# A change to a kernel

A Trainium2 kernel in raw Bass. Each change is traced through the code before it is run; then its result is given, and at the end why.

## The inputs

From the reference program:

~~~python
kernel_name = 'mk_decoder_postln_d1_seqx_r2_2adac8'
~~~

The reference program's inputs, by name, type and shape:

~~~text
x: float32 [16, 224, 512]
ctx_1024: float32 [16, 750, 512]
L0_attn_ln_gamma: float32 [512]
L0_attn_ln_beta: float32 [512]
L0_attn_w_qkv: float32 [512, 3072]
L0_attn_w_out: float32 [1024, 512]
L0_attn_log_temp: float32 [1]
L0_xattn_Wq: float32 [512, 512]
L0_xattn_bq: float32 [512]
L0_xattn_Wk: float32 [512, 512]
L0_xattn_bk: float32 [512]
L0_xattn_Wv: float32 [512, 512]
L0_xattn_bv: float32 [512]
L0_xattn_We: float32 [512, 512]
L0_xattn_be: float32 [512]
L0_ffn_ln1_weight: float32 [512]
L0_ffn_ln1_bias: float32 [512]
L0_ffn_ln2_weight: float32 [512]
L0_ffn_ln2_bias: float32 [512]
L0_ffn_qkv_weight: float32 [768, 512]
L0_ffn_proj_weight: float32 [512, 512]
L0_ffn_router_weight: float32 [512, 8]
L0_ffn_moe_w1: float32 [8, 512, 1024]
L0_ffn_moe_w2: float32 [8, 1024, 512]
~~~

## The kernel

This version passes the check below. Parts that the changes do not touch are left out, as marked.

~~~python
import math
from contextlib import ExitStack, contextmanager
import concourse.bass as bass
from concourse import mybir
F32 = mybir.dt.float32
BF16 = mybir.dt.bfloat16
I32 = mybir.dt.int32
U32 = mybir.dt.uint32
I16 = mybir.dt.int16
U8 = mybir.dt.uint8
ALU = mybir.AluOpType
ACT = mybir.ActivationFunctionType
# ... lines 13 to 15 left out
SBUF = 200 * 1024
SBUF_12 = 205 * 1024
SIZE = {F32: 4, I32: 4, U32: 4, BF16: 2, I16: 2, U8: 1}
P = 128
NB, NS, D = 16, 224, 512
T = NB * NS
TT = T // P
# ... lines 23 to 29 left out
ARENA_3 = 4 * 1024
BT = 3
ROW = D + 8
EPS = 1e-5
LG = 4
# ... lines 35 to 59 left out
    def __init__(self, eng, sem, base=0):
        self.eng, self.sem, self.base, self.n = eng, sem, base, 0
# ... lines 62 to 73 left out
def decoder_kernel(nc, a, out):
    V, S, G, PE = nc.vector, nc.scalar, nc.gpsimd, nc.tensor
    ctx = ExitStack()
    phase = Phases(nc)
    with ctx:
        arenas = []
        def open_arena(name, size, st):
            arenas.append((own(name, [P, size // 4], F32, st), {"low": 0, "high": size}))
            st.callback(arenas.pop)
        def own(name, shape, dt=F32, st=ctx, side="left"):
            return st.enter_context(nc.sbuf_tensor(name, shape, dt, side=side))
        def sb(name, shape, dt=F32, st=ctx, side="low"):
            arena, ends = arenas[-1]
            words = -(-math.prod(shape[1:]) * SIZE[dt] // 32) * 8
            was = ends[side]
            at = was if side == "low" else was - 4 * words
            ends[side] = at + 4 * words if side == "low" else at
            now = ends[side]
            assert ends["low"] <= ends["high"], (name, ends)
            def release():
                assert ends[side] == now, f"{name} is not the last buffer"
                ends[side] = was
            st.callback(release)
            used = math.prod(shape[1:]) * SIZE[dt] // 4
            flat = arena[0:shape[0], at // 4:at // 4 + used].bitcast(dt)
            if len(shape) == 2:
                return flat
            letters = "abcd"[:len(shape) - 1]
            sizes = dict(zip(letters, shape[1:]))
            return flat.rearrange(f"p ({' '.join(letters)}) -> p {' '.join(letters)}", **sizes)
# ... lines 104 to 115 left out
        ident = own("ident", [P, P])
# ... lines 117 to 129 left out
        psum = ps("psum", [P, 8, D])
# ... lines 131 to 150 left out
        def absolute_scale(name, partials, unit, factors, before=None):
# ... lines 152 to 238 left out
        IO = IN1 // P
# ... lines 240 to 250 left out
        LX = ExitStack()
        X = sb("x_rows", [P, TT, D], F32, LX, "high")
        stat = sb("ln_stat", [P, TT, 8], F32, LX, "high")
        with ExitStack() as st:
# ... lines 255 to 259 left out
            lv = sb("weight_levels", [P, 2, IO * D], I16, st)
            pieces = sb("ln_parts_of_rows", [P, TT, 6], F32, st)
            maxima = sb("maxima_by_partition", [P, 2, 8], F32, st)
            steps = sb("scale_steps_of_two", [P, 4, 2], F32, st)
# ... lines 264 to 398 left out
        with ExitStack() as st:
            lv = sb("h_levels", [P, 2, D], I16, st)
            hb = sb("h_ints", [P, 2, D], BF16, st)
            zeros = sb("zeros", [P, ROW], F32, st)
            with phase("hq", "z", "zd", "hl", "hb", "tr", "tm", "mm", "mt") as (block, (
# ... lines 404 to 435 left out
                def _(act):
                    def ints(n):
# ... lines 438 to 482 left out
        with ExitStack() as st:
# ... lines 484 to 486 left out
            lv = sb("qk_levels", [P, 2, 2, D], I16, st)
# ... lines 488 to 895 left out
        with ExitStack() as st:
            oq = sb("out_levels_T", [P, IN1 // P, T], BF16, st)
            lv = sb("out_levels", [P, IN1 // P, LG * P], I16, st)
            with phase("ow", "lv", "oq", "mm", "yk", "x") as (block, (levelled, oq_ready, mm_done, y_kept, x_in)):
# ... lines 900 to 913 left out
                def _(dve):
# ... lines 915 to 917 left out
                    for c in range(NCH1):
# ... lines 919 to 923 left out
                        V.tensor_copy(oq[:, :, rows], lv[:, :, :]).then_inc(oq_ready, 1)
# ... lines 925 to 955 left out
        with ExitStack() as st:
# ... lines 957 to 961 left out
            W = {n: sb(f"W{n}", [P, KC, D], F32, st) for n in "qkv"}
            with phase("yl", "yl", "xy", "ch", "var", "std", "rdy", "nrm", "o", "w", "e", "hi", "be") as (block, (
# ... lines 964 to 967 left out
                def _(sp):
                    for n in "qkv":
                        sp.dma_start(W[n][:, :, :], a["L0_xattn_W" + n].rearrange("(k p) n -> p k n", p=P)).then_inc(w_in, 16)
# ... lines 971 to 975 left out
                    for i in range(NCH1):
                        sp.wait_ge(normed, i + 1)
                        sp.dma_start(rows_of_x(x1_d, i), x_chunk(i)).then_inc(rows_out, 16)
                    sp.wait_ge(rows_out, 16 * NCH1)
# ... lines 980 to 986 left out
                def _(pool):
                    G.memset(nmx[:, :, :, :], 0.0)
                    G.memset(onesb[:, :], 1.0)
                    for i, n in enumerate("qkv"):
                        pool.wait_ge(high, i + 1)
                        G.tensor_tensor(Wl[n][:, :, :], W[n][:, :, :], Wh[n][:, :, :].bitcast(F32), ALU.subtract)
                @block.vector
                def _(dve):
                    ch = Chain(dve, chs)
                    def scales(i):
                        at = stat[:, chunk(i), :]
                        dve.wait_ge(std_done, i + 1)
# ... lines 999 to 1003 left out
                    for i in range(NCH1):
# ... lines 1005 to 1013 left out
                        V.tensor_scalar(stat[:, chunk(i), 4], stat[:, chunk(i), 7], col("eps"), -0.5, ALU.add, ALU.mult).then_inc(var_done, 1)
                        if i >= 1:
                            scales(i - 1)
                    dve.wait_ge(var_done, NCH1)
# ... lines 1018 to 1021 left out
                def _(act):
# ... lines 1023 to 1033 left out
                    for i in range(NCH1):
                        act.wait_ge(var_done, i + 1)
                        S.activation(stat[:, chunk(i), 1], stat[:, chunk(i), 7], ACT.Sqrt, bias=col("eps"), scale=1.0).then_inc(std_done, 1)
# ... lines 1037 to 1040 left out
                        if i >= NCH1 - 3:
                            n = "qkv"[i - (NCH1 - 3)]
                            act.wait_ge(w_in, 16 * 3)
                            S.copy(Wh[n][:, :, :], W[n][:, :, :]).then_inc(high, 1)
# ... lines 1045 to 1080 left out
        C, Q, K, VV, O, M = "ctx", "q", "k", "v", "out", "max"
# ... lines 1082 to 1113 left out
        def bank(unit):
            return DENSE_BANKS[ORDER.index(unit) % NDB]
# ... lines 1116 to 1131 left out
        with phase("x2", "c", "x", "y0", "y1", "yb", "cmm", "chi", "clo", "qmm", "qhi", "qmv", "kmm", "khi", "kmv", "vmm", "vmv", "rmm", "rfr", "nmx", "tmm", "tmv",
# ... lines 1133 to 1160 left out
            def _(sp):
# ... lines 1162 to 1168 left out
                def store(b, u):
                    sp.wait_ge(o_read, b * NO2 + NO2)
# ... lines 1171 to 1192 left out
            def _(pool):
                with pool.Fori(0, NB // 2) as pair:
                    for u in range(2):
                        b = pair * 2 + u
                        for g in range(NG2):
                            n = b * NG2 + g
                            for t, r in ((0, 0), (TP - 1, 1)):
                                pool.wait_ge(exp_done, n * TP + (t + 1))
                                pool.wait_ge(sum_mm, n * ROUNDS + (r + 1))
                                G.tensor_tensor(some_exps[:, r, :, :], prob[:, t, :, 0:NS], prob[:, t, :, NS:2 * NS], ALU.add).then_inc(paired, 1)
                                if g == 0 and r == 0:
                                    pool.wait_ge(y_in[u], y_count(b, u))
                                    G.tensor_tensor(y2[:, u, :, :], y2[:, u, :, :], be[:, :].unsqueeze(1).broadcast_to([HALF, 2, D]), ALU.add).then_inc(y_ready, 1)
                                if r == 0:
                                    pool.wait_ge(exp_done, n * TP + 2)
# ... lines 1208 to 1212 left out
            def _(pe):
# ... lines 1214 to 1219 left out
                def unit(kind, i, at, b, u):
# ... lines 1221 to 1253 left out
                    else:
# ... lines 1255 to 1258 left out
                        last.then_inc(o_mm, 1)
                def emptied(kind, i, b):
# ... lines 1261 to 1270 left out
                    else:
                        pe.wait_ge(o_read, b * NO2 + (i + 1))
# ... lines 1273 to 1282 left out
                def row_max(g, i):
# ... lines 1284 to 1289 left out
                    last.then_inc(r_mm, 1)
                def scores(g, t):
# ... lines 1292 to 1301 left out
                    last.then_inc(s_mm, 1)
                def values(u, g, t):
# ... lines 1304 to 1309 left out
                    last.then_inc(av_mm, 1)
# ... lines 1311 to 1316 left out
                def body(b, u, first, last):
                    b_next, b_before = b + 1, b - 1 if not first else None
                    for g in range(NG2):
# ... lines 1320 to 1325 left out
                        def next_max(i):
# ... lines 1327 to 1332 left out
                            else:
                                pe.wait_ge(exp_done, n * TP + i)
                            row_max(g_r, i)
                        def next_scores(t):
# ... lines 1337 to 1340 left out
                            else:
                                pe.wait_ge(exp_done, n * TP + t)
# ... lines 1343 to 1345 left out
                        def values_and_sums():
# ... lines 1347 to 1349 left out
                            for t in range(TP):
                                pe.wait_ge(exp_done, n * TP + (t + 1))
# ... lines 1352 to 1386 left out
            def _(act):
                def unit(kind, i, at, b, u):
                    if kind == M:
                        act.wait_ge(t_mm, b * NG2 + (i + 1))
                        S.copy(mxT[:, :], psum[:, at, :].bitcast(BF16)[:, 0:NS]).then_inc(t_moved, 1)
# ... lines 1392 to 1402 left out
                    elif kind == VV:
                        act.wait_ge(v_mm, b * NV2 + (i + 1))
                        S.copy(vR[:, u, i // 2, i % 2 * DV2:(i % 2 + 1) * DV2], psum[0:MC, at, 0:DV2]).then_inc(v_moved, 1)
                def body(b, u, first, last):
                    for g in range(NG2):
# ... lines 1408 to 1414 left out
                        for t in range(TP):
                            act.wait_ge(s_mm, n * TP + (t + 1))
                            act.wait_ge(av_mm, n * TP + (t + 1))
                            act.wait_ge(paired, n * ADDS + (1, 3, 4)[t])
                            S.activation(prob[:, t, :, :], score_psum(MC, 2 * NS), ACT.Exp, scale=SCALE2).then_inc(exp_done, 1)
# ... lines 1420 to 1427 left out
            def _(dve):
                PER = 4
                def unit(kind, i, at, b, u):
# ... lines 1431 to 1435 left out
                    elif kind == Q:
                        dve.wait_ge(q_high, b * NG2 + (i + 1))
                        V.scalar_tensor_tensor(qT_l[:, i, :], psum[:, at, 0:NS], bias[:, 0, i:i + 1], qT_h[:, i, :].bitcast(F32),
                                               ALU.add, ALU.subtract).then_inc(q_moved, 1)
                    elif kind == K:
                        dve.wait_ge(k_high, b * (2 * NG2) + (i + 1))
                        V.scalar_tensor_tensor(k_place(kT_l, i), psum[:, at, 0:HC], bias[:, 1, i // 2:i // 2 + 1], k_place(kT_h, i).bitcast(F32),
                                               ALU.add, ALU.subtract).then_inc(k_moved, 1)
                    elif kind == O:
                        if i == 0:
                            dve.wait_ge(y_ready, b + 1)
                        dve.wait_ge(o_mm, b * NO2 + (i + 1))
                        to = y2[:, u, i // 2, i % 2 * DV2:(i % 2 + 1) * DV2]
                        V.tensor_tensor(to, psum[0:HALF, at, 0:DV2], to, ALU.add).then_inc(o_read, 1)
                def reduce_max(m, i):
                    dve.wait_ge(r_mm, m * 4 + (i + 1))
                    return V.tensor_reduce(rmx[:, i // 2, i % 2, :], score_psum(HALF, HC), axis=AX.X, op=ALU.max).then_inc(r_free, 1)
                def combine(m, ch):
# ... lines 1454 to 1456 left out
                    V.scalar_tensor_tensor(nmx[:, :, :, 1], mm2[:, :, :], -1.0, nmx[:, :, :, 0], ALU.mult, ALU.subtract).then_inc(nmx_ready, 1)
# ... lines 1458 to 1489 left out
                def first():
                    dve.sem_inc(av_mm, TP)
# ... lines 1492 to 1507 left out
        open_arena("arena_3", ARENA_3, L3)
# ... lines 1509 to 1512 left out
        logit = sb("logits", [P, TT, E], F32, L3)
        top = sb("top_logits", [P, TT, 2], F32, L3)
        arg = sb("top_experts", [P, TT, 2], F32, L3)
        row_of_slot = sb("row_of_slot_by_tile", [P, E * TILES], I32, L3)
        expert_no = sb("expert_number", [P, 1], F32, L3)
# ... lines 1518 to 1524 stand in the diff
        RING = 4
        h1_row = sb("h1_then_token_experts_shares", [P, TT, ROW], F32, L3a, "high")
        h1, about = h1_row[:, :, 0:D], h1_row[:, :, D:ROW]
        h1_table = h1_d[1:1 + T, :].rearrange("(p g) d -> p g d", p=P)
        earlier_p = sb("ones_where_row_before", [P, P], F32, L3a)
        router = sb("router", [P, KC, E], F32, L3a)
# ... lines 1531 to 1535 left out
        with ExitStack() as st:
            amask = sb("minus_infinity_where_masked", [P, QR], F32, st)
            wb1 = sb("ln1_weight_bias", [P, 2, D], F32, st)
# ... lines 1539 to 1544 left out
            rst3 = sb("inverse_deviations", [P, NG3 + 3, 3, LG], F32, st)
            step3 = sb("newton_step", [P, 3, LG], F32, st)
            m8 = sb("top8", [P, LG, 8], F32, st)
            i8 = sb("top8_index", [P, LG, 8], U32, st)
            mx3 = sb("row_max", [P, LG * H3], F32, st)
            sum3 = sb("row_sum", [P, LG * H3], F32, st)
            inv3 = sb("inverse_row_sum", [P, LG * H3], F32, st)
# ... lines 1552 to 1565 stand in the diff
            xT2 = xT2.rearrange("p (t k n) -> p t k n", t=LG, k=KC)
            flat = work[:, :, :].rearrange("p a b -> p (a b)")
# ... lines 1568 to 1581 stand in the diff
                def projections(g):
                    return [("X", g, t) for t in range(LG)] + [("Q", g, j) for j in range(QH)] + [("K", g, 0), ("V", g, 0)]
                def routed(g):
                    return [("R", g, t) for t in range(LG)] + [("L", g, 0)]
                units += projections(0) + [("W", 0, n) for n in range(WQ, WN)]
                for g in range(NG3):
                    units += projections(g + 1) if g + 1 < NG3 else []
                    units += routed(g - 1) if g >= 1 else []
                    units += [("O", g, t) for t in range(LG)]
                units += routed(NG3 - 1)
# ... lines 1592 to 1597 stand in the diff
                def _(sp):
                    load_by_rows(sp, xr[:, 0, :, :], r2_d, 0, LG, x_in[0])
                    sp.dma_start(prj_r, a["L0_ffn_proj_weight"].rearrange("(t p) n -> p t n", p=P)).then_inc(p_in, 16)
                    for g in range(1, RING):
                        load_by_rows(sp, xr[:, g, :, :], r2_d, g * LG, LG, x_in[g])
# ... lines 1603 to 1605 left out
                    def store_h1(g):
                        sp.wait_ge(hn_ready, g + 1)
                        sp.dma_start(h1_table[:, g * LG:(g + 1) * LG, 0:D], h1[:, g * LG:(g + 1) * LG, :]).then_inc(h1_out, 16)
                    for g in range(NG3):
                        if g >= 1:
                            store_h1(g - 1)
                        sp.wait_ge(base_done, g * LG + LG)
                        sp.dma_start(base_rows[:, g * LG:(g + 1) * LG, :], xr[:, g % RING, :, :]).then_inc(rows_out, 16)
                        if g + RING < NG3:
                            sp.wait_ge(rows_out, 16 * (g + 1))
                            load_by_rows(sp, xr[:, g % RING, :, :], r2_d, (g + RING) * LG, LG, x_in[g % RING])
                    store_h1(NG3 - 1)
                    sp.wait_ge(rows_out, 16 * NG3)
                    sp.wait_ge(h1_out, 16 * NG3)
                @block.gpsimd
                def _(pool):
# ... lines 1622 to 1624 left out
                    for t in range(KC):
                        done = G.tensor_copy(prj_p[:, t], prj_r[:, t, :].rearrange("p (c j d) -> p j c d", c=KV, j=QH))
                    done.then_inc(prj_ready, 1)
                    for g in range(NG3):
                        for t in range(LG):
                            pool.wait_ge(o_read, g * LG + (t + 1))
                            G.tensor_tensor(xr[:, g % RING, t, :], xr[:, g % RING, t, :], raw[:, t, :], ALU.add).then_inc(base_done, 1)
# ... lines 1632 to 1639 stand in the diff
                            pe.wait_ge(q_moved, g * QH + (i + 1))
                        elif kind == "K":
                            pe.wait_ge(k_moved, g + 1)
                        elif kind == "V":
                            pe.wait_ge(v_moved, g + 1)
                        elif kind == "R":
                            pe.wait_ge(r_moved, g * LG + (i + 1))
                        elif kind == "L":
                            pe.wait_ge(l_moved, g + 1)
                        else:
                            pe.wait_ge(o_read, g * LG + (i + 1))
# ... lines 1651 to 1653 left out
                    def weights(n):
# ... lines 1655 to 1660 left out
                        for k in range(KC):
                            if n < 8:
                                last = PE.transpose(to[:, k * 96:(k + 1) * 96], qkv_r[:, n, k * P:(k + 1) * P], ident[0:96, 0:96])
                            else:
                                last = PE.transpose(to[:, k * P:(k + 1) * P], prj_p[:, n - 8, k].rearrange("p c d -> p (c d)"), ident[:, :])
                        last.then_inc(w_mm, 1)
                    def project(g):
                        pe.wait_ge(ln_ready, g + 1)
# ... lines 1669 to 1678 stand in the diff
                                last = PE.matmul(bank("Q", g, j), wq3[:, k, j, :], lnT[:, k, :], start=(k == 0), stop=(k == KC - 1))
                            last.then_inc(q_mm, 1)
                        bank_free("K", g, 0)
                        for k in range(KC):
                            last = PE.matmul(bank("K", g, 0), wk3[:, k, :], lnT[:, k, :], start=(k == 0), stop=(k == KC - 1))
                        last.then_inc(k_mm, 1)
                        bank_free("V", g, 0)
                        for t in range(LG):
                            for k in range(KC):
                                last = PE.matmul(bank("V", g, 0)[:, t * P:(t + 1) * P], lnT[:, k, t * P:(t + 1) * P], wv3[:, k, :],
                                                 start=(k == 0), stop=(k == KC - 1))
                        last.then_inc(v_mm, 1)
                    def scores(g):
# ... lines 1692 to 1698 stand in the diff
                                    rows = slice(t * P + r * QR, t * P + (r + 1) * QR)
                                    d = slice(c * DH3, (c + 1) * DH3)
                                    last = PE.matmul(psum[r * QR:(r + 1) * QR, c, t * P:(t + 1) * P], k3[d, rows], q3[d, :, rows], start=True, stop=True)
                        last.then_inc(s_mm, 1)
                    def values(g):
                        pe.wait_ge(et_ready, g + 1)
                        pe.wait_ge(v_moved, g + 1)
                        for t in range(LG):
                            for c in range(KV):
                                for r in range(4):
                                    keys = slice(r * QR, (r + 1) * QR)
                                    d = slice(c * DH3, (c + 1) * DH3)
                                    at = (c * LG + t) * P
                                    last = PE.matmul(psum[d, r, t * P:(t + 1) * P], v3[keys, g % 2, t, d], score[keys, at:at + P], start=True, stop=True)
                        last.then_inc(av_mm, 1)
                    def route(g):
                        pe.wait_ge(hn_ready, g + 1)
                        for t in range(LG):
                            bank_free("R", g, t)
                            for k in range(KC):
                                last = PE.transpose(bank("R", g, t)[:, k * P:(k + 1) * P], h1[:, g * LG + t, k * P:(k + 1) * P], ident[:, :])
                            last.then_inc(r_mm, 1)
                        bank_free("L", g, 0)
                        pe.wait_ge(wb2_in, 16 * 3)
                        for t in range(LG):
                            pe.wait_ge(r_moved, g * LG + (t + 1))
                            for k in range(KC):
# ... lines 1726 to 1736 stand in the diff
                    project(0)
                    for n in range(WQ, WN):
                        weights(n)
                    for g in range(NG3):
                        scores(g)
# ... lines 1742 to 1749 left out
                def _(act):
                    for j, n in enumerate(("weight", "bias")):
                        act.dma_start(wb1[:, j, :], a["L0_ffn_ln1_" + n].partition_broadcast(P)).then_inc(wb_in, 16)
                    act.dma_start(qkv_r, a["L0_ffn_qkv_weight"].rearrange("(t p) n -> p t n", p=96)).then_inc(w_in, 16)
                    def weights(n):
                        act.wait_ge(w_mm, n + 1)
                        from_ = bank("W", 0, n)
                        if n < 8:
                            from_ = from_[:, 0:KC * 96].rearrange("p (k j d) -> p k j d", k=KC, j=3)
                            d = slice(n // 2 * DH3, (n // 2 + 1) * DH3)
                            if n % 2 == 0:
                                done = S.copy(wq3[:, :, 0:3, d], from_)
                            else:
# ... lines 1763 to 1771 stand in the diff
                        S.activation(dev3[:, n, lo:hi, :], var3[:, n, lo:hi, :], ACT.Sqrt).then_inc(std_done, 1)
                    def project(g):
                        for t in range(LG):
                            act.wait_ge(xt_mm, g * LG + (t + 1))
                            if g >= 1:
                                act.wait_ge(v_mm, g)
                            S.copy(lnT[:, :, t * P:(t + 1) * P], bank("X", g, t).rearrange("p (k n) -> p k n", k=KC)).then_inc(xt_moved, 1)
                    def queries_keys_values(g):
                        for j in range(QH):
                            act.wait_ge(q_mm, g * QH + (j + 1))
                            if g >= 1:
                                act.wait_ge(s_mm, g)
                            S.copy(q3[:, j, :], bank("Q", g, j)).then_inc(q_moved, 1)
                        act.wait_ge(k_mm, g + 1)
                        S.copy(k3[:, :], bank("K", g, 0)).then_inc(k_moved, 1)
                        act.wait_ge(v_mm, g + 1)
                        if g >= 2:
                            act.wait_ge(av_mm, g - 1)
                        S.copy(v3[:, g % 2, :, :], bank("V", g, 0).rearrange("p (t n) -> p t n", t=LG)).then_inc(v_moved, 1)
                    def exps(g):
                        act.wait_ge(s_ready, g + 1)
                        S.activation(expo, expo, ACT.Exp).then_inc(exp_done, 1)
                    def attended(g):
# ... lines 1795 to 1803 stand in the diff
                            if g >= 1:
                                act.wait_ge(l_mm, g)
                            S.copy(xT2[:, t, :, :], bank("R", g, t).rearrange("p (k n) -> p k n", k=KC)).then_inc(r_moved, 1)
                        act.wait_ge(l_mm, g + 1)
                        S.copy(logit[:, g * LG:(g + 1) * LG, :], bank("L", g, 0)[:, 0:LG * E].rearrange("p (t e) -> p t e", t=LG)).then_inc(l_moved, 1)
                    deviations(0)
                    for n in range(WQ):
# ... lines 1811 to 1814 left out
                    for n in range(WQ, WN):
# ... lines 1816 to 1829 left out
                def _(dve):
# ... lines 1831 to 1844 left out
                    def base_variances(g):
                        dve.wait_ge(x_in[g % RING], 16 * NJ * (g // RING + 1))
# ... lines 1847 to 1861 left out
                    def inverse(n):
                        lo, hi = columns(n)
                        dve.wait_ge(std_done, n + 1)
                        v, y, s = var3[:, n, lo:hi, :], rst3[:, n, lo:hi, :], step3[:, lo:hi, :]
# ... lines 1866 to 1869 left out
                        ch.link(V.tensor_tensor(y, y, s, ALU.mult))
                    def normed(g):
                        if g == 0:
                            dve.wait_ge(wb_in, 32)
                        for t in range(LG):
# ... lines 1875 to 1886 stand in the diff
                            dve.wait_ge(av_mm, g)
                        ch.link(V.scalar_tensor_tensor(score.rearrange("p (x q) -> p x q", q=QR), psum[:, 0:4, :].rearrange("p c (x q) -> p (c x) q", q=QR),
                                                       SCALE3, amask[:, :].unsqueeze(1).broadcast_to([P, LG * H3, QR]), ALU.mult, ALU.add))
                        ch.link(V.transpose(expo, score))
                        rows = expo.rearrange("p (x k) -> p x k", k=QR)
                        ch.link(V.tensor_reduce(mx3[:, :], rows, axis=AX.X, op=ALU.max))
                        V.tensor_tensor(rows, rows, mx3[:, :].unsqueeze(2).broadcast_to([P, LG * H3, QR]), ALU.subtract).then_inc(s_ready, 1)
                    def probabilities(g):
                        dve.wait_ge(exp_done, g + 1)
                        rows = expo.rearrange("p (x k) -> p x k", k=QR)
                        ch.link(V.tensor_reduce(sum3[:, :], rows, axis=AX.X, op=ALU.add))
# ... lines 1898 to 1903 stand in the diff
                            if g >= 1:
                                dve.wait_ge(base_done, (g - 1) * LG + (t + 1))
                            V.tensor_tensor(raw[:, t, :], bank("O", g, t), xr[:, g % RING, t, :], ALU.add).then_inc(o_read, 1)
                            dve.wait_ge(o_read, g * LG + (t + 1))
                            done = V.bn_stats(parts3[:, 1, t, :], raw[:, t, :])
                        ch.link(done)
                    def ln2_centred(g):
                        if g == 0:
                            dve.wait_ge(wb2_in, 16 * 3)
                        for t in range(LG):
                            done = V.scalar_tensor_tensor(h1[:, g * LG + t, :], raw[:, t, :], mh3[:, g, t, 0:1], wb2[:, 0, :], ALU.subtract, ALU.mult)
                        ch.link(done)
                    def ln2_scaled(g):
                        for t in range(LG):
                            done = V.scalar_tensor_tensor(h1[:, g * LG + t, :], h1[:, g * LG + t, :], rst3[:, g + 3, 2, t:t + 1], wb2[:, 1, :], ALU.mult, ALU.add)
                        done.then_inc(hn_ready, 1)
                    base_variances(0)
                    dve.sem_inc(var_done, 1)
# ... lines 1922 to 1924 left out
                    dve.sem_inc(var_done, 1)
# ... lines 1926 to 1929 left out
                    def two_largest(g):
                        dve.wait_ge(l_moved, g + 1)
                        tiles = range(g * LG, (g + 1) * LG)
                        for t in tiles:
                            done = V.max(m8[:, t % LG, :], logit[:, t, :])
                        ch.link(done)
                        for t in tiles:
                            done = V.max_index(i8[:, t % LG, :], m8[:, t % LG, :], logit[:, t, :])
# ... lines 1938 to 1943 stand in the diff
                        dve.sem_inc(var_done, 1)
                        shifted(g)
                        inverse(g + 2)
                        if g >= 1:
                            ln2_centred(g - 1)
# ... lines 1949 to 1954 stand in the diff
                            base_variances(g + 3)
                        if g >= 2:
                            two_largest(g - 2)
                        residual(g)
                    ln2_variances(NG3 - 1)
                    dve.sem_inc(var_done, 1)
# ... lines 1961 to 1965 left out
        with ExitStack() as st:
# ... lines 1967 to 1995 left out
            with phase("sl", "id", "df", "ex", "ch", "ready", "mm", "w", "st", "hot", "tb") as (block, (
                    ids_done, diff, exp2_done, chs, counted, ranked, written, about_out, hot, table_done)):
                @block.sync
                def _(sp):
                    sp.wait_ge(written, 1)
                    sp.dma_start(h1_table[:, :, D:ROW], about).then_inc(about_out, 16)
                    sp.wait_ge(about_out, 16)
                @block.gpsimd
                def _(pool):
                    G.iota(e_id[:, :], [[1, E]], base=0, channel_multiplier=0, allow_small_or_imprecise_dtypes=True).then_inc(ids_done, 1)
                    G.iota(tok[:, :], [[1, TT]], base=1, channel_multiplier=TT, allow_small_or_imprecise_dtypes=True).then_inc(ids_done, 1)
# ... lines 2007 to 2015 left out
                def _(pe):
                    pe.wait_ge(counted, 1)
                    PE.matmul(psum[:, 0, 0:E], earlier_p[:, :], total[:, :], start=True, stop=True).then_inc(ranked, 1)
# ... lines 2019 to 2025 left out
                def _(dve):
                    ch = Chain(dve, chs)
                    V.tensor_tensor(e2[:, 0, :], top[:, :, 1], top[:, :, 0], ALU.subtract).then_inc(diff, 1)
# ... lines 2029 to 2047 left out
                    from_, to = sums_a, sums_b
                    for back in (1, 2, 4, 8, 16):
                        ch.link(V.tensor_tensor(to[:, FRONT:, :], from_[:, FRONT:, :], from_[:, FRONT - back:FRONT + TT - back, :], ALU.add))
                        from_, to = to, from_
# ... lines 2052 to 2111 left out
        with phase("mo", "w1", "w2", "h1", "h2", "r1", "r2", "g0", "g1", "tm", "th", "tr", "fm", "ge", "gh", "gr",
# ... lines 2113 to 2228 left out
            def _(act):
                def high_w1(e):
# ... lines 2231 to 2233 left out
                    for k in range(KC):
                        S.copy(w1h[:, k, :], w1[:, k, :]).then_inc(w1_high, 1)
                def high_w2(e):
                    act.wait_ge(w2_in, e * 16 + 16)
                    act.wait_ge(y_mm, e * (BLOCKS * BT) + BT)
                    for k in range(KC):
                        S.copy(w2h[:, 2 * k:2 * k + 2, :], w2[:, 2 * k:2 * k + 2, :]).then_inc(w2_high, 1)
                def high_x(q, b):
                    if not (isinstance(b, int) and b == 0):
                        act.wait_ge(f_mm, b * NF)
                    for t in range(BT):
                        act.wait_ge(t_mm, b * BT + (t + 1 + BT))
                        S.copy(xTh[:, :, x_cols(q, t)], x_psum(t, tile_rows(q, t))).then_inc(xT_high, 1)
                def body(e, v, q, b, u, more):
# ... lines 2248 to 2250 left out
                    for f in range(NF):
# ... lines 2252 to 2257 left out
                        S.copy(gTh[:, f, 0:n], gT[:, f % 2, 0:n]).then_inc(g_high, 1)
# ... lines 2259 to 2268 left out
            def _(dve):
                def rest_w1(e):
                    for k in range(KC):
                        dve.wait_ge(w1_high, e * KC + k + 1)
                        V.tensor_tensor(w1l[:, k, :], w1[:, k, :], w1h[:, k, :].bitcast(F32), ALU.subtract).then_inc(w1_rest, 1)
                def rest_w2(e):
                    for k in range(KC):
                        dve.wait_ge(w2_high, e * KC + k + 1)
                        V.tensor_tensor(w2l[:, 2 * k:2 * k + 2, :], w2[:, 2 * k:2 * k + 2, :], w2h[:, 2 * k:2 * k + 2, :].bitcast(F32),
                                        ALU.subtract).then_inc(w2_rest, 1)
                def rest_x(q, b):
                    for t in range(BT):
                        dve.wait_ge(xT_high, BT * b + t + 1)
                        cols = x_cols(q, t)
                        V.tensor_tensor(xTl[:, :, cols], x_psum(t, tile_rows(q, t)), xTh[:, :, cols].bitcast(F32), ALU.subtract).then_inc(xT_rest, 1)
# ... lines 2284 to 2298 left out
                def body(e, v, q, b, u, more):
# ... lines 2300 to 2302 left out
                    for f in range(NF):
                        dve.wait_ge(g_high, b * NF + f + 1)
                        V.tensor_tensor(gTl[:, f, 0:n], gT[:, f % 2, 0:n], gTh[:, f, 0:n].bitcast(F32), ALU.subtract).then_inc(g_rest, 1)
# ... lines 2306 to 2325 left out
        with ExitStack() as st:
# ... lines 2327 to 2331 left out
            with phase("cb", "ch", "var", "std", "rdy", "nrm", "o", *[f"x{i}" for i in range(NCH)]) as (block, (
# ... lines 2333 to 2336 left out
                def _(sp):
                    for i in range(NCH):
                        sp.dma_start(xf[:, chunk(i), :], base_rows[:, chunk(i), :]).then_inc(x_in[i], 16)
                    for i in range(NCH):
                        sp.wait_ge(normed, i + 1)
                        for j in range(NJ):
                            sp.dma_start(by_rows(out_d, i * LG, LG)[j], xf[j * NB:(j + 1) * NB, chunk(i), :]).then_inc(rows_out, 16)
                    sp.wait_ge(rows_out, 16 * NCH * NJ)
                @block.vector
                def _(dve):
                    ch = Chain(dve, chs)
                    def scales(i):
                        at = fstat[:, chunk(i), :]
                        dve.wait_ge(std_done, i + 1)
# ... lines 2351 to 2355 left out
                    for i in range(NCH):
# ... lines 2357 to 2364 left out
                        V.tensor_scalar(fstat[:, chunk(i), 4], fstat[:, chunk(i), 7], col("eps"), -0.5, ALU.add, ALU.mult).then_inc(var_done, 1)
                        if i >= 1:
                            scales(i - 1)
                    dve.wait_ge(var_done, NCH)
                    scales(NCH - 1)
                @block.scalar
                def _(act):
# ... lines 2372 to 2376 left out
                    for i in range(NCH):
                        act.wait_ge(var_done, i + 1)
                        S.activation(fstat[:, chunk(i), 1], fstat[:, chunk(i), 7], ACT.Sqrt, bias=col("eps"), scale=1.0).then_inc(std_done, 1)
# ... lines 2380 to 2396 left out
~~~

## The check

Each version is built for the chip and then run in the instruction-level simulator with its race detector on. The run must end, and the outputs must be finite and agree with the reference within bounds. A version can fail by a data race, a semaphore race, a deadlock, NaN or inf, wrong values, a read of memory that it has not written, or a refusal by the build. The simulator fills memory that was never written with NaN and refuses most reads of bytes that still belong to an earlier tile. The race detector takes semaphore waits and drains, with what follows from them, as order. Queue order serves between TensorE's matmuls and transposes, except in the row-tile case below; on another engine it does not order a compute instruction's write after an earlier compute instruction's read, whatever the distance. It also counts as data races, when nothing orders them, two engines on one PSUM bank and 32-partition quadrant, reads included; two matmuls from different row tiles of one tiling mode into one bank and quadrant; and two Pool instructions in which different Q7 cores both read or both write the same 16 partitions, the cores being counted from each operand's start partition. A wait on an engine's compute instruction covers its earlier compute instructions. Most reads of SBUF or PSUM bytes last written under another tensor's name are refused, padding included.

## Change 1, to the kernel above

~~~diff
--- before.py
+++ after.py
@@ -1518,7 +1518,9 @@
         spare_row = sb("row_of_empty_slot_plus_one", [P, BT], F32, L3)
         share = sb("shares", [P, TT, 2], F32, L3)
         L3a = ExitStack()
-        open_arena("arena_3_attn", SBUF - ARENA_3, L3a)
+        ao_h, ao_l = (own("attn_T_" + n, [P, LG, 4, P], F32R, L3a) for n in ("high", "rest"))
+        wp_h, wp_l = (own("w_proj_T_" + n, [P, 4, D], F32R, L3a) for n in ("high", "rest"))
+        open_arena("arena_3_attn", SBUF_12 - ARENA_3 - 32 * 1024, L3a)
         NG3 = TT // LG
         QH = H3 // KV
         QR = P // KV
@@ -1552,14 +1554,11 @@
             wq3 = sb("w_q_T", [P, KC, QH, P], F32, st)
             wk3 = sb("w_k_T", [P, KC, P], F32, st)
             wv3 = sb("w_v_T", [P, KC, P], F32, st)
-            wp3 = sb("w_proj_T", [P, QH, D], F32, st)
             xr = sb("x_rows_then_base", [P, RING, LG, D], F32, st)
-            lnx = sb("ln1_rows", [P, LG, D], F32, st)
             lnT = sb("ln1_T", [P, KC, LG * P], F32, st)
             q3 = sb("q_T", [P, QH, LG * P], F32, st)
             k3 = sb("k_T", [P, LG * P], F32, st)
             v3 = sb("v_rows", [P, 2, LG, P], F32, st)
-            aoT = sb("attn_T", [P, LG, QH, P], F32, st)
             work = sb("weight_rows_then_scores", [P, 4, 4 * D], F32, st)
             score, expo, raw, xT2 = (work[:, i, :] for i in range(4))
             raw = raw.rearrange("p (t d) -> p t d", t=LG)
@@ -1568,14 +1567,16 @@
             qkv_r = flat[0:96, 0:8 * D].rearrange("p (t d) -> p t d", t=8)
             prj_r = work[:, 2, :].rearrange("p (t d) -> p t d", t=KC)
             prj_p = work[:, 3, :].rearrange("p (t j c d) -> p t j c d", t=KC, j=QH, c=KV)
-            ints = aoT[:, :, :, :].rearrange("p t j n -> p (t j) n")
+            ints = h1_row.rearrange("p t r -> p (t r)")[:, TT * ROW - 12 * P:].rearrange("p (i n) -> p i n", n=P)
+            def ln1_rows(g):
+                return h1[:, g * LG:(g + 1) * LG, :]
             ids = ints[:, 0:5, :].bitcast(I32)
             idf, rank_f = ints[:, 5:10, :], ints[:, 10:12, :]
             with phase("a3", "w", "pr", "wb", "w2", "io", "pp", "wm", "wv", *[f"x{i}" for i in range(RING)], "ln", "xm", "xv", "qm", "qv", "km", "kv", "vm", "vv",
-                       "sm", "sr", "ex", "et", "am", "av", "om", "or", "bd", "hn", "rm", "rv", "lm", "lv", "var", "std", "o", "ho", "ch", "cs") as (block, (
+                       "sm", "sr", "ex", "et", "am", "om", "or", "bd", "hn", "rm", "rv", "lm", "lv", "var", "std", "o", "ho", "ch", "cs", "ah", "ar", "wh", "wr") as (block, (
                     w_in, p_in, wb_in, wb2_in, iota_done, prj_ready, w_mm, w_moved, xi0, xi1, xi2, xi3, ln_ready, xt_mm, xt_moved, q_mm, q_moved, k_mm, k_moved, v_mm, v_moved,
-                    s_mm, s_ready, exp_done, et_ready, av_mm, ao_moved, o_mm, o_read, base_done, hn_ready, r_mm, r_moved, l_mm, l_moved,
-                    var_done, std_done, rows_out, h1_out, chs, steps)):
+                    s_mm, s_ready, exp_done, et_ready, av_mm, o_mm, o_read, base_done, hn_ready, r_mm, r_moved, l_mm, l_moved,
+                    var_done, std_done, rows_out, h1_out, chs, steps, ao_high, ao_rest, wp_high, wp_rest)):
                 x_in = (xi0, xi1, xi2, xi3)
                 WQ, WN = 8, 12
                 units = [("W", 0, n) for n in range(WQ)]
@@ -1592,6 +1593,10 @@
                 place = {u: n for n, u in enumerate(units)}
                 def bank(*u):
                     return psum[:, 4 + place[u] % 4, :]
+                def attended_psum(r):
+                    return psum[:, r, :].rearrange("p (t j q) -> p t j q", t=LG, j=QH)
+                def key_rows(tile, r):
+                    return tile[:, :, :, r * QR:(r + 1) * QR]
                 def columns(n):
                     return (0 if n < NG3 else 2, 3 if n >= 3 else 2)
                 @block.sync
@@ -1632,8 +1637,10 @@
                 @block.tensor
                 def _(pe):
                     def emptied(kind, g, i):
-                        if kind == "W":
+                        if kind == "W" and i < WQ:
                             pe.wait_ge(w_moved, i + 1)
+                        elif kind == "W":
+                            pe.wait_ge(wp_rest, i - WQ + 1)
                         elif kind == "X":
                             pe.wait_ge(xt_moved, g * LG + (i + 1))
                         elif kind == "Q":
@@ -1669,10 +1676,10 @@
                         for t in range(LG):
                             bank_free("X", g, t)
                             for k in range(KC):
-                                last = PE.transpose(bank("X", g, t)[:, k * P:(k + 1) * P], lnx[:, t, k * P:(k + 1) * P], ident[:, :])
+                                last = PE.transpose(bank("X", g, t)[:, k * P:(k + 1) * P], ln1_rows(g)[:, t, k * P:(k + 1) * P], ident[:, :])
                             last.then_inc(xt_mm, 1)
                         pe.wait_ge(xt_moved, g * LG + LG)
-                        pe.wait_ge(w_moved, WN if g else WQ)
+                        pe.wait_ge(w_moved, WQ)
                         for j in range(QH):
                             bank_free("Q", g, j)
                             for k in range(KC):
@@ -1692,7 +1699,7 @@
                         pe.wait_ge(q_moved, g * QH + QH)
                         pe.wait_ge(k_moved, g + 1)
                         if g >= 1:
-                            pe.wait_ge(ao_moved, g * LG)
+                            pe.wait_ge(ao_rest, g * LG)
                         for t in range(LG):
                             for r in range(4):
                                 for c in range(KV):
@@ -1726,11 +1733,15 @@
                                 last = PE.matmul(bank("L", g, 0)[:, t * E:(t + 1) * E], xT2[:, t, k, :], router[:, k, :], start=(k == 0), stop=(k == KC - 1))
                         last.then_inc(l_mm, 1)
                     def out(g):
+                        if g == 0:
+                            pe.wait_ge(wp_rest, WN - WQ)
+                        pe.wait_ge(ao_rest, g * 4 + 4)
                         for t in range(LG):
-                            pe.wait_ge(ao_moved, g * LG + (t + 1))
                             bank_free("O", g, t)
                             for j in range(QH):
-                                last = PE.matmul(bank("O", g, t), aoT[:, t, j, :], wp3[:, j, :], start=(j == 0), stop=(j == QH - 1))
+                                PE.matmul(bank("O", g, t), ao_h[:, t, j, :], wp_h[:, j, :], start=(j == 0), stop=False)
+                                PE.matmul(bank("O", g, t), ao_h[:, t, j, :], wp_l[:, j, :], start=False, stop=False)
+                                last = PE.matmul(bank("O", g, t), ao_l[:, t, j, :], wp_h[:, j, :], start=False, stop=(j == QH - 1))
                             last.then_inc(o_mm, 1)
                     for n in range(WQ):
                         weights(n)
@@ -1763,9 +1774,9 @@
                                 S.copy(wq3[:, :, 3, d], from_[:, :, 0, :])
                                 S.copy(wk3[:, :, d], from_[:, :, 1, :])
                                 done = S.copy(wv3[:, :, d], from_[:, :, 2, :])
+                            done.then_inc(w_moved, 1)
                         else:
-                            done = S.copy(wp3[:, :, (n - 8) * P:(n - 7) * P], from_.rearrange("p (j o) -> p j o", j=QH))
-                        done.then_inc(w_moved, 1)
+                            S.copy(wp_h[:, :, (n - WQ) * P:(n - WQ + 1) * P], from_.rearrange("p (j o) -> p j o", j=QH)).then_inc(wp_high, 1)
                     def deviations(n):
                         act.wait_ge(var_done, n + 1)
                         lo, hi = columns(n)
@@ -1795,9 +1806,8 @@
                         act.wait_ge(av_mm, g + 1)
                         if g >= 1:
                             act.wait_ge(o_mm, g * LG)
-                        for t in range(LG):
-                            S.copy(aoT[:, t, :, :].rearrange("p j (r q) -> p r j q", r=4),
-                                   psum[:, 0:4, t * P:(t + 1) * P].rearrange("p r (j q) -> p r j q", j=QH)).then_inc(ao_moved, 1)
+                        for r in range(4):
+                            S.copy(key_rows(ao_h, r), attended_psum(r)).then_inc(ao_high, 1)
                     def route(g):
                         for t in range(LG):
                             act.wait_ge(r_mm, g * LG + (t + 1))
@@ -1875,12 +1885,10 @@
                             x = xr[:, g % RING, t, :]
                             done = V.tensor_scalar(x, x, mv3[:, g, t, 0:1], rst3[:, g, 0, t:t + 1], ALU.subtract, ALU.mult)
                         ch.link(done)
-                        if g >= 1:
-                            dve.wait_ge(xt_mm, g * LG)
                         for t in range(LG):
-                            done = V.scalar_tensor_tensor(lnx[:, t, :], xr[:, g % RING, t, :], rst3[:, g, 1, t:t + 1], wb1[:, 0, :], ALU.mult, ALU.mult)
+                            done = V.scalar_tensor_tensor(ln1_rows(g)[:, t, :], xr[:, g % RING, t, :], rst3[:, g, 1, t:t + 1], wb1[:, 0, :], ALU.mult, ALU.mult)
                         ch.link(done)
-                        V.tensor_tensor(lnx[:, :, :], lnx[:, :, :], wb1[:, 1, :].unsqueeze(1).broadcast_to([P, LG, D]), ALU.add).then_inc(ln_ready, 1)
+                        V.tensor_tensor(ln1_rows(g), ln1_rows(g), wb1[:, 1, :].unsqueeze(1).broadcast_to([P, LG, D]), ALU.add).then_inc(ln_ready, 1)
                     def shifted(g):
                         dve.wait_ge(s_mm, g + 1)
                         if g >= 1:
@@ -1898,6 +1906,18 @@
                         ch.link(V.reciprocal(inv3[:, :], sum3[:, :]))
                         ch.link(V.tensor_tensor(rows, rows, inv3[:, :].unsqueeze(2).broadcast_to([P, LG * H3, QR]), ALU.mult))
                         V.transpose(score, expo).then_inc(et_ready, 1)
+                    def attended_rests(g):
+                        if g >= 1:
+                            dve.wait_ge(o_mm, g * LG)
+                        for r in range(4):
+                            dve.wait_ge(ao_high, g * 4 + (r + 1))
+                            V.tensor_tensor(key_rows(ao_l, r), attended_psum(r), key_rows(ao_h, r).bitcast(F32), ALU.subtract).then_inc(ao_rest, 1)
+                    def weight_rests():
+                        for n in range(WQ, WN):
+                            at = slice((n - WQ) * P, (n - WQ + 1) * P)
+                            dve.wait_ge(wp_high, n - WQ + 1)
+                            V.tensor_tensor(wp_l[:, :, at], bank("W", 0, n).rearrange("p (j o) -> p j o", j=QH),
+                                            wp_h[:, :, at].bitcast(F32), ALU.subtract).then_inc(wp_rest, 1)
                     def residual(g):
                         for t in range(LG):
                             dve.wait_ge(o_mm, g * LG + (t + 1))
@@ -1938,6 +1958,7 @@
                         ch.link(done)
                         V.tensor_copy(top[:, g * LG:(g + 1) * LG, :], m8[:, :, 0:2])
                         ch.link(V.tensor_copy(arg[:, g * LG:(g + 1) * LG, :], i8[:, :, 0:2]))
+                    weight_rests()
                     for g in range(NG3):
                         if g >= 1:
                             ln2_variances(g - 1)
@@ -1949,6 +1970,7 @@
                         probabilities(g)
                         if g >= 1:
                             ln2_scaled(g - 1)
+                        attended_rests(g)
                         if g + 2 < NG3:
                             normed(g + 2)
                         if g + 3 < NG3:
~~~

### Trace

1. The hunks in order.
   - Space: four own tensors `ao_h`, `ao_l`, `wp_h`, `wp_l` (F32R), and an arena of `SBUF_12 - ARENA_3 - 32 * 1024`.
   - Buffers: `wp3`, `lnx` and `aoT` leave the arena.
   - `ints` moves to the tail of `h1_row`; `ln1_rows(g)` is a slice of `h1`. Semaphores `av`/`ao_moved` go, and `ah`, `ar`, `wh`, `wr` come.
   - Helpers: `attended_psum` over PSUM banks 0 to 3, and `key_rows`, a slice of `ao_h` or `ao_l`.
   - PE: `emptied` for W units 8 to 11, the transposes' source, the `w_moved` wait, the `ao_rest` wait in `scores`, three matmuls per j in `out`.
   - ACT: `weights` for n >= 8 writes `wp_h`; `attended` writes `ao_h`.
   - DVE: `normed` writes `h1` and loses a wait; `attended_rests` and `weight_rests` are added and called.

2. Constants. T = 16·224 = 3584, TT = 28, LG = 4, NG3 = 7. The literal 4 in `[P, LG, 4, P]` stands for QH: `prj_p` splits 512 columns as c, j, d, and the loops `for r in range(4)` with `r * QR` need QR = 32, so KV = 4; four queries per key group give the old `psum[:, 0:4, t*P:(t+1)*P]` with "(j q)" = 128, hence QH = 4. `attended_psum(r)` is then 4·4·32 = 512 words, one bank. `key_rows(ao_h, r)` is [128, 4, 4, 32]. The old copy put bank r, column (t, j, q) at `aoT[t, j, r*32+q]`; the new one does the same. The mapping holds.

3. Does the arena still fit? Each new own tensor is 8 KiB: 4·4·128·4 = 8192 and 4·512·4 = 8192; together 32 KiB. The arena is 205 − 4 − 32 = 169 KiB = 173056 bytes. Printed contents: `h1_row` 58240, `earlier_p` 512, `amask` 128, `wb1` 4096, `rst3` 480, `step3` 64, `m8` and `i8` 256, three row sums 768, `wq3` 8192, `wk3` and `wv3` 4096, `xr` 32768, `lnT` 8192, `q3` 8192, `k3` 2048, `v3` 4096, `work` 32768. The sum is 164896. That leaves 8160 for `router` and the buffers on lines 1539-1544, which are left out. `wb2` takes 4096 of it; `mv3`, `mh3`, `var3`, `dev3` and `parts3` are a few hundred bytes each by their indices, under 2 KiB in all. About 2 KiB remains, so the arena fits on what can be seen.
   The whole attention space rises from 200 to 205 KiB. The Trainium skill's SBUF page gives about 208 KiB usable. `SBUF_12` is a constant of the passing code; the other own tensors are left out apart from `ident` at 512 bytes, so that total cannot be closed exactly.

4. Semaphore unpacking. The first name row has 8 + 4 + 9 = 21 names and the second 23. The targets are 21 on the first line, then 13 + 6 + 4 = 23. They line up: `"am", "om", "or"` meet `av_mm, o_mm, o_read`, and `"ah", "ar", "wh", "wr"` meet the last four.

5. `ints` in `h1_row`: 28·520 = 14560 words, start 14560 − 1536 = 13024, and 12·128 = 1536 words reach the end exactly. Word 13024 is row 25, column 24. Can `ln1_rows` overwrite live ids? Only group 6 (rows 24 to 27) touches them, in `normed(6)`, called at g = 4. The set-up that consumes ids is on left-out lines; it feeds `amask` and the index tables, and `amask` is already read in `shifted(0)`. By g = 4 DVE has passed many `ch.link` waits, each covering its earlier reads. Pool's iota precedes them through `iota_done`. The bytes stay under the one arena's name. The pad columns of rows 25 to 27 are `about`, which is stored only after `written` in the following phase.

6. `normed` without the `xt_mm` wait. It protected a single `lnx` that every group reused. `ln1_rows(g)` has its own rows 4g to 4g+3, so `normed(1)` writes rows 4 to 7 while PE reads rows 0 to 3. What about the second writer, `ln2_centred(g)`? It runs in iteration g+1, after `residual(g)` waited `o_mm` up to 4g+4. Those PE instructions follow `project(g)`, and a wait covers PE's earlier instructions, so the transposes have read. The in-place add is ordered by `ch.link(done)` ahead of it. `store_h1(g)` and `route(g)` wait `hn_ready`, so neither sees the LN1 rows.

7. Projection weights. PE W8..W11 occupy places 18 to 21 (8 W, 4 X, 4 Q, K, V come before). ACT: `S.copy(wp_h...).then_inc(wp_high, 1)`. DVE waits `wp_high` 1..4, reads `bank("W", 0, n)` and raises `wp_rest` 1..4. The two reads of one bank are therefore ordered, as PSUM collisions require. X(1,0) at place 22 reuses W8's bank, and `emptied` waits `wp_rest` 1, which implies ACT's copy too. `w_moved` now ends at 8, and `pe.wait_ge(w_moved, WQ)` asks for 8 in every group; the old WN would never have been met. `prj_p`, aliased to `xT2`, is read by PE before `route` can write it.

8. Could `weight_rests` block? DVE calls it before the g loop. It needs ACT's weights 8 to 11, which need PE's `project(0)` and the Q, K, V moves. Those need `ln_ready` 1, from `normed(0)`, and two early `var_done` increments, both printed before the loop. `deviations(g + 2)` belongs to the third and later increments, inside the loop. ACT's exact lines 1811-1814 are left out, but `inverse(g + 2)` sitting after the in-loop increment fits. No cycle shows.

9. Attended halves, g = 0. After `av_mm` 1 ACT copies banks 0 to 3, `ao_high` 1..4. DVE waits r+1 before reading bank r, so ACT may read bank 1 while DVE reads bank 0: different banks. `ao_rest` reaches 4. `out(0)` waits 4, plus `wp_rest` 4.
   g = 1: `scores(1)` writes banks 0 to 3 after `ao_rest` 4, which orders both readers. ACT rewrites `ao_h` after `o_mm` 4; `out(0)` itself waited `ao_rest` 4, so DVE's reads of `ao_h` are done. DVE rewrites `ao_l` after `o_mm` 4. g = 6: `ao_high` 25..28, `ao_rest` 28, `out(6)` waits 28. Counts close.

10. Cycle in the loop? DVE now waits for ACT's `attended(g)` before `normed(g + 2)`. PE's `project(g + 1)` needs `normed(g + 1)`, done an iteration earlier (or before the loop). `route(g - 1)` needs `hn_ready` g, from `ln2_scaled(g - 1)`, which is before `attended_rests(g)`. `values(g)` needs `et_ready`, also before. `attended(g)` waits `o_mm` 4g, from the previous group. `residual(g)`, which frees the O banks, comes after `attended_rests(g)`, which does not need `out(g)`. Whichever order lines 1742-1749 give to `project`, `route` and `values`, nothing there waits on a later DVE step. `base_variances(g + 3)` at g = 1 needs group 4's load, freed by Pool's `base_done` 4, which follows `o_read` from `residual(0)`. It is free.

11. Operands and numbers. Both matmul operands are F32R, written as F32R by ACT and DVE, and read back through `.bitcast(F32)`, as `gTh` and `gTl` are. `start=(j == 0)` stands on one matmul per bank, the first of 12, and the last has stop at j = 3; no second `first_mm` clears the PSUM page's bits. hh + hl + lh leaves out only low times low, a term of second order. DVE takes one PSUM and one SBUF input, within the skill's limit of one PSUM input.

12. Weighing. No access without an order and no unmet count was found. The riskiest new access is DVE's read of banks 0 to 3 next to ACT and the following scores; `dve.wait_ge(ao_high, g * 4 + (r + 1))` and `pe.wait_ge(ao_rest, g * LG)` close it. What remains open is the SBUF total of 205 KiB with unseen own tensors. The forecast is a pass.

Verdict before the run: it passes the check (chance of passing: 84 in 100).

### Result

The version passed the check. It also gave the right result on a Trainium2 chip.

## Why change 1 passed

A near version failed with a data race:

~~~text
RaceCondition: Single-core race (core 0)
WRITE(arena_3_attn) without proper synchronization with prior op WRITE(arena_3_attn) which is Pool instruction #692, but this WRITE is only synchronized with Pool instructions through #691.
Prior Instruction I-31006 :  PL Iota out=[dt.int32@arena_3_attn_set+28704:[[43264, 128], [1, 128]]] pattern=[[0, 128]] base=0 channel_multiplier=1 
[cut]
~~~

From that version to this one (the hunks that bear on the fault; one other is left out):

~~~diff
--- before.py
+++ after.py
@@ -1568,5 +1568,5 @@
             prj_r = work[:, 2, :].rearrange("p (t d) -> p t d", t=KC)
             prj_p = work[:, 3, :].rearrange("p (t j c d) -> p t j c d", t=KC, j=QH, c=KV)
-            ints = h1_row.rearrange("p t r -> p (t r)")[:, 0:12 * P].rearrange("p (i n) -> p i n", n=P)
+            ints = h1_row.rearrange("p t r -> p (t r)")[:, TT * ROW - 12 * P:].rearrange("p (i n) -> p i n", n=P)
             def ln1_rows(g):
                 return h1[:, g * LG:(g + 1) * LG, :]
@@ -1594,8 +1594,8 @@
                 def bank(*u):
                     return psum[:, 4 + place[u] % 4, :]
-                def attended_psum(t):
-                    return psum[:, 0:4, t * P:(t + 1) * P].rearrange("p r (j q) -> p r j q", j=QH)
-                def by_blocks(tile, t):
-                    return tile[:, t, :, :].rearrange("p j (r q) -> p r j q", r=4)
+                def attended_psum(r):
+                    return psum[:, r, :].rearrange("p (t j q) -> p t j q", t=LG, j=QH)
+                def key_rows(tile, r):
+                    return tile[:, :, :, r * QR:(r + 1) * QR]
                 def columns(n):
                     return (0 if n < NG3 else 2, 3 if n >= 3 else 2)
@@ -1807,6 +1807,6 @@
                         if g >= 1:
                             act.wait_ge(o_mm, g * LG)
-                        for t in range(LG):
-                            S.copy(by_blocks(ao_h, t), attended_psum(t)).then_inc(ao_high, 1)
+                        for r in range(4):
+                            S.copy(key_rows(ao_h, r), attended_psum(r)).then_inc(ao_high, 1)
                     def route(g):
                         for t in range(LG):
@@ -1910,7 +1910,7 @@
                         if g >= 1:
                             dve.wait_ge(o_mm, g * LG)
-                        for t in range(LG):
-                            dve.wait_ge(ao_high, g * LG + (t + 1))
-                            V.tensor_tensor(by_blocks(ao_l, t), attended_psum(t), by_blocks(ao_h, t).bitcast(F32), ALU.subtract).then_inc(ao_rest, 1)
+                        for r in range(4):
+                            dve.wait_ge(ao_high, g * 4 + (r + 1))
+                            V.tensor_tensor(key_rows(ao_l, r), attended_psum(r), key_rows(ao_h, r).bitcast(F32), ALU.subtract).then_inc(ao_rest, 1)
                     def weight_rests():
                         for n in range(WQ, WN):
~~~

The riskiest place is the new home of `ints`. Pool's iotas write its first two blocks, and LN1 rows now live in `h1`, in the same bytes.

With `TT * ROW - 12 * P`, `ints` starts at word 13024, row 25 column 24. Of the LN1 writes only `normed(6)` meets it, called at g = 4. By then `residual(3)` has waited `base_done` up to 12. In Pool's program the iotas can only stand in the left-out lines ahead of its first copy, and a wait on an engine's compute instruction covers its earlier compute instructions (a rule of the check).

The near version used `[:, 0:12 * P]`: 1536 words, rows 0 to 2. The message's Iota is at +28704 with stride 43264. 43264 − 14560 = 28704, so it writes the first 128 words of `h1_row`, row 0. The other WRITE is likely `normed(0)`'s `scalar_tensor_tensor` into `ln1_rows(0)`, ordered with Pool only through #691, one short of #692.

The near version also had `attended_psum(t)` spanning banks 0 to 3, so ACT's copy of t + 1 could meet DVE's read of t in the same banks. The check and the Trainium skill's PSUM page both call that a collision. This is not run: the message stops at the iota. One bank per r, behind `ao_high`, removes it.

The trace in hindsight. Step 5 decided it, with step 9 closing the bank question. No step that bears on the result is false; step 11 is loose, since in the printed lines only the high halves (`ao_h`, `wp_h`, `gTh`) are read back through `.bitcast(F32)`, not `gTl` or the rests. Recounts agree: 164896 bytes listed with 8160 left, 21 and 23 semaphore names, W8 to W11 at places 18 to 21, `ao_high` 25 to 28 in the last group.

Step 5 leaned on "many `ch.link` waits" and on `iota_done`, whose wait is left out; the printed `base_done` wait in `residual` is the firmer line for the iota writes. Steps 3 and 8 rested on left-out lines: sizes such as `wb2`, the other own tensors, and ACT's order around `deviations`. The pass settles both, space and deadlock. The message's stride of 43264 words confirms the arena of 173056 bytes.

To carry over. When scratch is moved into a buffer that also gains an early new writer, find which rows each covers and which wait orders the scratch's writer before the first overlapping write. When two engines read the same PSUM result in turn, check that steps which nothing orders do not share a bank and 32-partition quadrant.
